# Pool-engine schedule of the expert-row gathers, spread over three slots per attention group

A Trainium2 kernel in raw Bass, reviewed for correctness before it was run.

## The reference

~~~python
import numpy as np
import jax
import jax.numpy as jnp
def _softmax(x, axis=-1):
    return jax.nn.softmax(x, axis=axis)
def _gelu(x):
    return jax.nn.gelu(x, approximate=True)
def _silu(x):
    return jax.nn.silu(x)
def _sigmoid(x):
    return jax.nn.sigmoid(x)
def _layernorm(x, axis=-1, eps=1e-05):
    m = jnp.mean(x, axis=axis, keepdims=True)
    v = jnp.var(x, axis=axis, keepdims=True)
    return (x - m) / jnp.sqrt(v + eps)
def _scatter_add(tgt, idx, src, axis=0):
    return tgt.at[idx].add(src)
def _segment_sum(src, seg, n):
    return jax.ops.segment_sum(src, seg, n)
kernel_name = 'mk_recurrent_d2_jaxref_r8_fd8f37'
def setup_inputs(seed: int=0):
    np.random.seed(seed)
    _w = jnp.asarray
    def _L0_attn_setup():
        import jax, jax.numpy as jnp
        import numpy as np
        DIM = 512
        N_HEADS = 32
        N_KV_HEADS = 8
        HEAD_DIM = DIM // N_HEADS
        N_REP = N_HEADS // N_KV_HEADS
        THETA = 10000.0
        B, S = (4, 128)
        def _rope_cos_sin(seq_len):
            freqs = 1.0 / THETA ** (jnp.arange(0, HEAD_DIM, 2, dtype=jnp.float32) / HEAD_DIM)
            t = jnp.arange(seq_len, dtype=jnp.float32)
            ang = jnp.outer(t, freqs)
            return (jnp.cos(ang), jnp.sin(ang))
        def _apply_rope(x, cos, sin):
            xr = x[..., 0::2]
            xi = x[..., 1::2]
            c = cos[None, :, None, :]
            s = sin[None, :, None, :]
            out_r = xr * c - xi * s
            out_i = xr * s + xi * c
            return jnp.stack([out_r, out_i], axis=-1).reshape(x.shape)
        key = jax.random.key(seed)
        ks = jax.random.split(key, 5)
        sc = 1.0 / np.sqrt(DIM).astype(np.float32)
        x = jax.random.normal(ks[0], (B, S, DIM), jnp.float32)
        wq = jax.random.normal(ks[1], (DIM, N_HEADS * HEAD_DIM), jnp.float32) * sc
        wk = jax.random.normal(ks[2], (DIM, N_KV_HEADS * HEAD_DIM), jnp.float32) * sc
        wv = jax.random.normal(ks[3], (DIM, N_KV_HEADS * HEAD_DIM), jnp.float32) * sc
        wo = jax.random.normal(ks[4], (N_HEADS * HEAD_DIM, DIM), jnp.float32) * sc
        return {'x': x, 'wq': wq, 'wk': wk, 'wv': wv, 'wo': wo}
    _L0_attn_in = _L0_attn_setup()
    def _L0_ffn_setup():
        import jax, jax.numpy as jnp
        import numpy as np
        TOP_K = 2
        key = jax.random.key(seed)
        k0, k1, k2 = jax.random.split(key, 3)
        B, S, D, H, E = (4, 256, 512, 512, 8)
        sc = 1.0 / np.sqrt(D).astype(np.float32)
        x = jax.random.normal(k0, (B, S, D), dtype=jnp.float32)
        W_gate = jax.random.normal(k1, (D, E), dtype=jnp.float32) * sc
        b_gate = jnp.zeros((E,), dtype=jnp.float32)
        W_e = jax.random.normal(k2, (E, D, H), dtype=jnp.float32) * sc
        b_e = jnp.zeros((E, H), dtype=jnp.float32)
        return {'x': x, 'W_gate': W_gate, 'b_gate': b_gate, 'W_e': W_e, 'b_e': b_e}
    _L0_ffn_in = _L0_ffn_setup()
    def _L1_attn_setup():
        import jax, jax.numpy as jnp
        import numpy as np
        N_STATE = 64
        SEQ_L = 512
        BATCH, HCH = (16, 64)
        DT_MIN, DT_MAX = (0.001, 0.1)
        def _make_DPLR_HiPPO(N):
            P = np.sqrt(1 + 2 * np.arange(N))
            A = P[:, None] * P[None, :]
            A = np.tril(A) - np.diag(np.arange(N))
            nhippo = -A
            p = 0.5 * np.sqrt(2 * np.arange(1, N + 1) + 1.0)
            q = 2 * p
            S = nhippo + p[:, None] * q[None, :]
            Lambda, V = np.linalg.eig(S)
            Vc = V.conj().T
            p_t = Vc @ p
            q_t = Vc @ q.conj()
            return (Lambda, p_t, q_t, Vc)
        def _ri(z):
            return np.stack([z.real, z.imag], axis=-1).astype(np.float32)
        def _cplx(x_ri):
            return x_ri[..., 0] + 1j * x_ri[..., 1]
        def _s4_kernel(Lambda, p, q, B, Ct, step, L):
            Omega = jnp.exp(-2j * jnp.pi * (jnp.arange(L) / L))
            g = 2.0 / step * ((1.0 - Omega) / (1.0 + Omega))
            c = 2.0 / (1.0 + Omega)
            denom = g[:, None] - Lambda[None, :]
            cauchy = lambda v: (v[None, :] / denom).sum(-1)
            k00 = cauchy(Ct.conj() * B)
            k01 = cauchy(Ct.conj() * p)
            k10 = cauchy(q.conj() * B)
            k11 = cauchy(q.conj() * p)
            at_roots = c * (k00 - k01 * (1.0 / (1.0 + k11)) * k10)
            return jnp.fft.ifft(at_roots, L).real
        key = jax.random.key(seed)
        k_u, k_ct, k_b, k_d, k_ls = jax.random.split(key, 5)
        Lambda, p, q, Vc = _make_DPLR_HiPPO(N_STATE)
        u = jax.random.normal(k_u, (BATCH, HCH, SEQ_L), dtype=jnp.float32)
        Ct_ri = jax.random.normal(k_ct, (1, N_STATE, 2), dtype=jnp.float32) / np.sqrt(N_STATE)
        Bp = jax.random.normal(k_b, (N_STATE, 1), dtype=jnp.float32) / np.sqrt(N_STATE)
        D = jax.random.uniform(k_d, (1,), dtype=jnp.float32)
        log_step = jax.random.uniform(k_ls, (1,), dtype=jnp.float32, minval=np.log(DT_MIN), maxval=np.log(DT_MAX))
        return {'u': u, 'Lambda_ri': jnp.asarray(_ri(Lambda)), 'p_ri': jnp.asarray(_ri(p)), 'q_ri': jnp.asarray(_ri(q)), 'Vc_ri': jnp.asarray(_ri(Vc)), 'Ct_ri': Ct_ri, 'Bp': Bp, 'D': D, 'log_step': log_step}
    _L1_attn_in = _L1_attn_setup()
    def _L1_ffn_setup():
        import jax, jax.numpy as jnp
        import numpy as np
        BLOCK = 128
        def _dequant(weight, scale_inv):
            O, I = weight.shape
            w = weight.reshape(O // BLOCK, BLOCK, I // BLOCK, BLOCK)
            w = w * scale_inv[:, None, :, None]
            return w.reshape(O, I)
        key = jax.random.key(seed)
        k_x, k_w, k_s, k_b = jax.random.split(key, 4)
        B, S, IN, OUT = (2, 256, 512, 512)
        x = jax.random.normal(k_x, (B, S, IN), dtype=jnp.float32)
        w = jax.random.normal(k_w, (OUT, IN), dtype=jnp.float32) * 0.02
        weight = w.astype(jnp.float8_e4m3fn).astype(jnp.float32)
        weight_scale_inv = jax.random.uniform(k_s, (OUT // BLOCK, IN // BLOCK), dtype=jnp.float32, minval=0.5, maxval=1.5)
        bias = jax.random.normal(k_b, (OUT,), dtype=jnp.float32) * 0.01
        return {'x': x, 'weight': weight, 'weight_scale_inv': weight_scale_inv, 'bias': bias}
    _L1_ffn_in = _L1_ffn_setup()
    _d = {'L0_attn_x': _L0_attn_in['x'], 'L0_attn_wq': _L0_attn_in['wq'], 'L0_attn_wk': _L0_attn_in['wk'], 'L0_attn_wv': _L0_attn_in['wv'], 'L0_attn_wo': _L0_attn_in['wo'], 'L0_ffn_W_gate': _L0_ffn_in['W_gate'], 'L0_ffn_b_gate': _L0_ffn_in['b_gate'], 'L0_ffn_W_e': _L0_ffn_in['W_e'], 'L0_ffn_b_e': _L0_ffn_in['b_e'], 'L1_attn_Lambda_ri': _L1_attn_in['Lambda_ri'], 'L1_attn_p_ri': _L1_attn_in['p_ri'], 'L1_attn_q_ri': _L1_attn_in['q_ri'], 'L1_attn_Vc_ri': _L1_attn_in['Vc_ri'], 'L1_attn_Ct_ri': _L1_attn_in['Ct_ri'], 'L1_attn_Bp': _L1_attn_in['Bp'], 'L1_attn_D': _L1_attn_in['D'], 'L1_attn_log_step': _L1_attn_in['log_step'], 'L1_ffn_weight': _L1_ffn_in['weight'], 'L1_ffn_weight_scale_inv': _L1_ffn_in['weight_scale_inv'], 'L1_ffn_bias': _L1_ffn_in['bias']}
    _x0 = _d['L0_attn_x']
    _d['L0_attn_x'] = jax.random.normal(jax.random.fold_in(jax.random.key(seed), 1), (4, 512, 512), dtype=_x0.dtype)
    del _x0
    return _d
def reference(L0_attn_x, L0_attn_wq, L0_attn_wk, L0_attn_wv, L0_attn_wo, L0_ffn_W_gate, L0_ffn_b_gate, L0_ffn_W_e, L0_ffn_b_e, L1_attn_Lambda_ri, L1_attn_p_ri, L1_attn_q_ri, L1_attn_Vc_ri, L1_attn_Ct_ri, L1_attn_Bp, L1_attn_D, L1_attn_log_step, L1_ffn_weight, L1_ffn_weight_scale_inv, L1_ffn_bias):
    def _L0_attn_ref(x, wq, wk, wv, wo):
        import jax, jax.numpy as jnp
        import numpy as np
        DIM = 512
        N_HEADS = 32
        N_KV_HEADS = 8
        HEAD_DIM = DIM // N_HEADS
        N_REP = N_HEADS // N_KV_HEADS
        THETA = 10000.0
        B, S = (4, 128)
        def _rope_cos_sin(seq_len):
            freqs = 1.0 / THETA ** (jnp.arange(0, HEAD_DIM, 2, dtype=jnp.float32) / HEAD_DIM)
            t = jnp.arange(seq_len, dtype=jnp.float32)
            ang = jnp.outer(t, freqs)
            return (jnp.cos(ang), jnp.sin(ang))
        def _apply_rope(x, cos, sin):
            xr = x[..., 0::2]
            xi = x[..., 1::2]
            c = cos[None, :, None, :]
            s = sin[None, :, None, :]
            out_r = xr * c - xi * s
            out_i = xr * s + xi * c
            return jnp.stack([out_r, out_i], axis=-1).reshape(x.shape)
        bsz, seq_len, _ = x.shape
        q = (x @ wq).reshape(bsz, seq_len, N_HEADS, HEAD_DIM)
        k = (x @ wk).reshape(bsz, seq_len, N_KV_HEADS, HEAD_DIM)
        v = (x @ wv).reshape(bsz, seq_len, N_KV_HEADS, HEAD_DIM)
        cos, sin = _rope_cos_sin(seq_len)
        q = _apply_rope(q, cos, sin)
        k = _apply_rope(k, cos, sin)
        k = jnp.repeat(k, N_REP, axis=2)
        v = jnp.repeat(v, N_REP, axis=2)
        scores = jnp.einsum('bqhd,bkhd->bhqk', q, k) / np.float32(np.sqrt(HEAD_DIM))
        mask = jnp.triu(jnp.full((seq_len, seq_len), -jnp.inf, dtype=scores.dtype), k=1)
        scores = scores + mask
        attn = jax.nn.softmax(scores.astype(jnp.float32), axis=-1).astype(q.dtype)
        out = jnp.einsum('bhqk,bkhd->bqhd', attn, v).reshape(bsz, seq_len, N_HEADS * HEAD_DIM)
        return out @ wo
    def _L0_ffn_ref(x, W_gate, b_gate, W_e, b_e):
        import jax, jax.numpy as jnp
        import numpy as np
        TOP_K = 2
        logits = x @ W_gate + b_gate
        _, top_idx = jax.lax.top_k(logits, TOP_K)
        y_all = jax.nn.relu(jnp.einsum('bsd,edh->bseh', x, W_e) + b_e)
        y = jnp.take_along_axis(y_all, top_idx[..., None], axis=2)
        return y.mean(axis=2)
    def _L1_attn_ref(u, Lambda_ri, p_ri, q_ri, Vc_ri, Ct_ri, Bp, D, log_step):
        import jax, jax.numpy as jnp
        import numpy as np
        N_STATE = 64
        SEQ_L = 512
        BATCH, HCH = (16, 64)
        DT_MIN, DT_MAX = (0.001, 0.1)
        def _make_DPLR_HiPPO(N):
            P = np.sqrt(1 + 2 * np.arange(N))
            A = P[:, None] * P[None, :]
            A = np.tril(A) - np.diag(np.arange(N))
            nhippo = -A
            p = 0.5 * np.sqrt(2 * np.arange(1, N + 1) + 1.0)
            q = 2 * p
            S = nhippo + p[:, None] * q[None, :]
            Lambda, V = np.linalg.eig(S)
            Vc = V.conj().T
            p_t = Vc @ p
            q_t = Vc @ q.conj()
            return (Lambda, p_t, q_t, Vc)
        def _ri(z):
            return np.stack([z.real, z.imag], axis=-1).astype(np.float32)
        def _cplx(x_ri):
            return x_ri[..., 0] + 1j * x_ri[..., 1]
        def _s4_kernel(Lambda, p, q, B, Ct, step, L):
            Omega = jnp.exp(-2j * jnp.pi * (jnp.arange(L) / L))
            g = 2.0 / step * ((1.0 - Omega) / (1.0 + Omega))
            c = 2.0 / (1.0 + Omega)
            denom = g[:, None] - Lambda[None, :]
            cauchy = lambda v: (v[None, :] / denom).sum(-1)
            k00 = cauchy(Ct.conj() * B)
            k01 = cauchy(Ct.conj() * p)
            k10 = cauchy(q.conj() * B)
            k11 = cauchy(q.conj() * p)
            at_roots = c * (k00 - k01 * (1.0 / (1.0 + k11)) * k10)
            return jnp.fft.ifft(at_roots, L).real
        L = u.shape[-1]
        Lambda = _cplx(Lambda_ri)
        p = _cplx(p_ri)
        q = _cplx(q_ri)
        Vc = _cplx(Vc_ri)
        Ct = _cplx(Ct_ri).reshape(-1)
        B = (Vc @ Bp.astype(Vc.dtype)).reshape(-1)
        step = jnp.exp(log_step)[0]
        K = _s4_kernel(Lambda, p, q, B, Ct, step, L).astype(u.dtype)
        n = 2 * L
        y = jnp.fft.irfft(jnp.fft.rfft(u, n=n) * jnp.fft.rfft(K, n=n), n=n)[..., :L]
        return y + D[0] * u
    def _L1_ffn_ref(x, weight, weight_scale_inv, bias):
        import jax, jax.numpy as jnp
        import numpy as np
        BLOCK = 128
        def _dequant(weight, scale_inv):
            O, I = weight.shape
            w = weight.reshape(O // BLOCK, BLOCK, I // BLOCK, BLOCK)
            w = w * scale_inv[:, None, :, None]
            return w.reshape(O, I)
        w_deq = _dequant(weight, weight_scale_inv)
        out = jnp.einsum('bsi,oi->bso', x, w_deq)
        return out + bias
    x = L0_attn_x
    xn = _layernorm(x, axis=-1)
    s = _L0_attn_ref(xn, L0_attn_wq, L0_attn_wk, L0_attn_wv, L0_attn_wo)
    g = _silu(_L0_ffn_ref(xn, L0_ffn_W_gate, L0_ffn_b_gate, L0_ffn_W_e, L0_ffn_b_e))
    x = x + s * g
    xn = _layernorm(x, axis=-1)
    s = _L1_attn_ref(xn, L1_attn_Lambda_ri, L1_attn_p_ri, L1_attn_q_ri, L1_attn_Vc_ri, L1_attn_Ct_ri, L1_attn_Bp, L1_attn_D, L1_attn_log_step)
    g = _silu(_L1_ffn_ref(xn, L1_ffn_weight, L1_ffn_weight_scale_inv, L1_ffn_bias))
    x = x + s * g
    return x
_drawn_inputs = setup_inputs
def setup_inputs(seed=0):
    import zlib
    import numpy as np
    out = dict(_drawn_inputs(seed))
    spreads = {'L0_ffn_b_gate': (0.0, 0.605), 'L0_ffn_b_e': (0.0, 0.8)}
    factors = {'L1_attn_Lambda_ri': 8.0,
     'L1_attn_p_ri': 8.0,
     'L1_attn_q_ri': 8.0,
     'L1_attn_Vc_ri': 8.0,
     'L1_attn_Ct_ri': 8.0,
     'L1_attn_Bp': 8.0,
     'L1_ffn_bias': 8.0}
    for name, (base, spread) in spreads.items():
        noise = np.random.default_rng([zlib.crc32(name.encode()), seed]).standard_normal(out[name].shape)
        drawn = base * np.exp(spread * noise) if base else spread * noise
        out[name] = jnp.asarray(drawn.astype(out[name].dtype))
    for name, factor in factors.items():
        out[name] = (out[name] * factor).astype(out[name].dtype)
    return out
~~~

## The kernel before

This version passed the check below.

Parts that the change does not touch are left out, as marked.

~~~python
from contextlib import ExitStack
import numpy as np
import concourse.bass as bass
from concourse import mybir
from concourse.alu_op_type import AluOpType as ALU
ACT = mybir.ActivationFunctionType
AX = mybir.AxisListType
F32 = mybir.dt.float32
BF16 = mybir.dt.bfloat16
U32 = mybir.dt.uint32
F32R = mybir.dt.float32r
I32 = mybir.dt.int32
P = 128
NB, S, D = 4, 512, 512
KB = D // P
TPB = S // P
NT = NB * TPB
H, HD, KV = 32, 16, 8
R = H // KV
E, TOPK = 8, 2
NS = 64
MT = NT * TOPK + E - 1
MPB = -(-MT // NB)
EPS = 1e-5
NEG = -1.0e30
VW = 32
KVG = 2 * KV * HD + E
NQK = KB + 1
HALF = R // 2
BLOCKS = [(j, t) for j in range(TPB) for t in range(j, TPB)]
PAIRED = [((0, 0), (0, 1)), ((0, 2), (0, 3)), ((2, 2), (2, 3)), ((1, 1), (3, 3)), ((1, 2), (1, 3))]
ORDER = [0, 2, 3, 1]
GAPS = 5
PLAN = ("x" * 13 + "oxooxo" + "x" * 7 + "xooxoo" + "x" * 7 + "xooxoo" + "x" * 6)
SIX, EIGHT = (2, 1, 1, 1, 1), (2, 2, 1, 1, 2)
NONE = (0,) * GAPS
SIZES = [NONE, (0, 0, 0, 2, 2)] + [SIX, EIGHT] * 12 + [SIX, SIX] + [SIX, EIGHT, (2, 2, 1, 1, 0), NONE]
QUARTERS = [SIZES[KV * b:KV * (b + 1)] for b in range(NB)]
def schedule():
    units, tile = [], 0
    token_tile = 0
    for kind in PLAN:
        units.append((kind, tile if kind == "x" else token_tile))
        tile, token_tile = tile + (kind == "x"), token_tile + (kind == "o")
    assert tile == MT
    work, at = {}, 0
    for b in range(NB):
        for h, counts in enumerate(QUARTERS[b]):
            for gap, n in enumerate(counts):
                work[b, h, gap] = [(*divmod(q, KB),) for q in range(at, at + n)]
                at += n
    assert at == KB * len(units)
    return units, work
UNITS, WORK = schedule()
def times_of(k):
    return {UNITS[n][1]: 4 * (b * KV + h) + min(gap, 3) for (b, h, gap), quarters in WORK.items() for n, q in quarters
            if q == k and UNITS[n][0] == "x"}
def ended(b, h, *gaps):
    return [UNITS[n] for gap in gaps for n, k in WORK[b, h, gap] if k == KB - 1]
def turns():
    first, last, at = times_of(0), times_of(KB - 1), {}
    for m in range(MT):
        t = first[m] - 2 + m if m < 2 else max(first[m] - 2, last[m - 2])
        t += -1 if t % 2 == 0 and (m < 2 or t > last[m - 2]) else t % 2 == 0
        assert t < first[m]
        at.setdefault((t // (4 * KV), t // 4 % KV, t % 4 // 2), []).append(m)
    return at
TURNS = turns()
COLS = {}
_at = 0
for _name, _n in (("ident", P), ("mask", S), ("tri", P), ("cos", TPB * 8), ("sin", TPB * 8), ("s4", 16),
                  ("lower", E * E), ("i128", NT), ("i128m", MT + 1), ("tile", MT), ("iota", P), ("tilenum", TOPK * NT), ("part", 1), ("half", 1), ("eps", 1), ("minus", 1), ("sel", E), ("quarter", 1)):
    COLS[_name] = (_at, _at + _n)
    _at += _n
NCONST = _at
def constants():
    c = np.zeros((P, NCONST), np.float32)
    def put(name, a):
        c[:, COLS[name][0]:COLS[name][1]] = np.asarray(a, np.float32).reshape(-1, COLS[name][1] - COLS[name][0])
    p = np.arange(P)
    put("ident", np.eye(P))
    put("mask", np.where(np.arange(S)[None, :] - (S - P) > p[:, None], NEG, 0.0))
    put("tri", p[:, None] < p[None, :])
    freq = (np.float32(1.0) / np.float32(10000.0) ** (np.arange(0, HD, 2, dtype=np.float32) / np.float32(HD))).astype(np.float32)
    angle = (np.arange(S, dtype=np.float32)[:, None] * freq[None, :]).astype(np.float32).astype(np.float64)
    put("cos", np.cos(angle).reshape(TPB, P, 8).transpose(1, 0, 2).reshape(P, -1))
    put("sin", np.sin(angle).reshape(TPB, P, 8).transpose(1, 0, 2).reshape(P, -1))
    theta = 2 * np.pi * np.arange(D) / D
    s4 = np.stack([1 - np.cos(theta), np.sin(theta), (1 + np.cos(theta)) / 2, -np.sin(theta) / 2])
    put("s4", s4.reshape(4, KB, P).transpose(2, 0, 1).reshape(P, -1))
    put("lower", (np.arange(E)[None, :] < np.arange(E)[:, None]).reshape(1, -1))
    put("i128", P * np.arange(NT)[None, :])
    put("tile", np.arange(MT)[None, :])
    put("i128m", P * np.arange(MT + 1)[None, :])
    put("iota", p[None, :])
    put("tilenum", np.arange(TOPK * NT)[None, :] % NT)
    put("part", p)
    put("half", -0.5)
    put("eps", EPS)
    put("minus", -1.0)
    put("quarter", p // 32)
    put("sel", np.arange(E)[None, :] == p[:, None] % 32)
    ang = 2 * np.pi * ((np.arange(D)[:, None] * np.arange(D)[None, :]) % D) / D
    dft = np.stack([np.cos(ang), -np.sin(ang)]) / D
    return c, dft.astype(np.float32)
def due(n):
    return not isinstance(n, int) or n > 0
def nth(b, u):
    return b * (TPB // 2) + u // 2 + 1
def alone(e):
    e.nop(nofuse=True)
def aligned(address):
    return (address + 31) // 32 * 32
class Steps:
    def __init__(self):
        self.base, self.k, self.loop, self.per, self.start = 0, 0, None, 0, 0
    def one(self):
        self.k += 1
        return 1
    def count(self):
        n = self.base + self.k
        assert n > 0
        return n if self.loop is None else (self.loop - self.start) * self.per + n
    def enter(self, loop, per, start=1):
        self.close()
        self.loop, self.per, self.start = loop, per, start
    def leave(self, start, end):
        assert self.k == self.per, (self.k, self.per)
        self.base += self.per * (end - start)
        self.loop, self.k = None, 0
# ... lines 131 to 133 left out
def build(nc, x_d, wq_d, wk_d, wv_d, wo_d, wg_d, bg_d, we_d, be_d, lam_d, p_d, q_d, vct_d, ct_d, bp_d, dd_d,
          step_d, wft_d, sc_d, bf_d, const_d, dft_d, out_d):
    ctx = ExitStack()
    with ctx:
        def sb(name, shape, dt=F32):
            return ctx.enter_context(nc.sbuf_tensor(name, shape, dt))
        def ps(name, shape, dt=F32):
            return ctx.enter_context(nc.psum_tensor(name, shape, dt))
        def sem(name):
            return ctx.enter_context(nc.semaphore(name))
        def sems(name, n):
            return [sem(f"{name}{i}") for i in range(n)]
        xn_d = nc.dram_tensor("xn_rows", [NT * P, D], F32).ap()
        y_d = nc.dram_tensor("expert_rows", [MT * P, D], F32).ap()
        kpad_d = nc.dram_tensor("s4_taps_rows", [P, P + D], F32).ap()
        qk_d = nc.dram_tensor("turned_parts", [NB, 2, NQK * P, S], F32).ap()
# ... lines 150 to 155 left out
        def const(name):
            return cst[:, COLS[name][0]:COLS[name][1]]
        ident = const("ident")
        ident_b = sb("ident_b", [P, P], BF16)
# ... lines 160 to 170 left out
        kt = sb("kt", [P, 2, 2, S], F32R)
        v_tok = sb("v_tok", [P, NB, TPB, KV * HD])
        starts["toep"] = aligned(nc.sbuf_base)
        toep = sb("toep", [P, D])
# ... lines 175 to 178 left out
        slots = sb("slots", [P, TOPK, NT], U32)
        slots_i = sb("slots_i", [P, KB, MT], U32)
        eid_i = sb("eid_i", [1, MT], I32)
        be3 = sb("be3", [P, D], BF16)
        sel_e = sb("sel_e", [P, E, P], BF16)
        inv_step = sb("inv_step", [P, 1])[:, :]
        NAR = 18440
# ... lines 186 to 188 left out
        def take(shape, dt=F32, restart=None):
            if restart is not None:
                used[0] = restart
            n = int(np.prod(shape[1:]))
            words = n if dt in (F32, U32, I32) else (n + 1) // 2
            a = arena[:, used[0]:used[0] + words]
            used[0] += words
            assert used[0] <= NAR, used[0]
            if dt != F32:
                a = a.bitcast(dt)
            names = "abcdef"[:len(shape) - 1]
            if len(shape) > 2:
                a = a.rearrange(f"p ({' '.join(names)}) -> p {' '.join(names)}",
                                **{m: k for m, k in zip(names, shape[1:])})
            return a
        bank = [ps(f"bank{i}", [P, D])[:, :] for i in range(6)]
        bank67 = ps("bank67", [P, 2 * D])
        bank += [bank67[:, 0:D], bank67[:, D:2 * D]]
        qk_turned = bank67[:, 0:NQK * P].rearrange("p (k t) -> p k t", k=NQK)
        def parts(name, shape, space, word):
            return nc.alloc_sbuf_tensor_at(name, shape, F32R, offset=starts[space] + 4 * word)
        a_load = sem("a_load")
        a_wq, a_w = sem("a_wq"), sem("a_w")
# ... lines 212 to 230 left out
        qt_first = parts("qt_first", [P, HALF, S], "s_tok", 2 * NQK * P + 2 * 2 * NQK * 2 * P)
        assert 2 * NQK * P + 2 * 2 * NQK * 2 * P + HALF * S <= NB * TPB * D
        xin = take([P, TPB, D], restart=0)
        xn = take([P, 2, D])
        xh = parts("xh", [P, 2, KB, P], "arena", used[0])
        take([P, 2, KB, P])
        proj_high, proj_low = (parts(name, [P, KB * (D + KVG)], space, word)
                               for name, space, word in (("proj_high", "w_e", (E - E // NB) * KB * D), ("proj_low", "w_proj", 0)))
        assert D + KVG <= E // NB * D
        cut = KB * D
        wq_parts, wkvg_parts = ([w[:, span].rearrange("p (k n) -> p k n", k=KB) for w in (proj_high, proj_low)]
                                for span in (slice(0, cut), slice(cut, None)))
        rt = take([P, 2, 2, D + KV * HD])
        stats = take([P, TPB, 8])
        mv = take([P, TPB, 2])
# ... lines 246 to 268 left out
        RB_AT = 10496 + S + TPB * 2 * R * HD
        assert used[0] <= RB_AT - 2 * D
        xl = parts("xl", [P, 2, KB, P], "arena", RB_AT - 2 * D)
        picks = take([P, TOPK, NT, E], restart=RB_AT)
# ... lines 273 to 280 left out
        slot_p = take([P, TOPK, NT])
        eid_f = take([P, MT])
        compared = arena[:, RB_AT + 2 * NT * E:RB_AT + 2 * NT * E + MT * E]
        of_tile = take([P, TOPK * NT, 2, MT], BF16)
        of_place = take([P, TOPK * NT, P], BF16)
        assert used[0] <= 16640, used[0]
        r_chosen = sem("r_chosen")
        r_count = sem("r_count")
# ... lines 289 to 293 left out
        ahead_of, count_of = bank[4][:, 0:P], bank[4][:, P:P + E]
        of_slot, turned_tokens = bank[4][:, 0:2 * MT], bank[4][:, P:P + KB * MT]
        ON_DVE = TOPK * NT // 2
        def turned_x(b, u):
            return ps_t[0 if isinstance(b, int) and b == NB - 1 else u % 2]
        AHEAD = ((0, 1, 2), (3, 4, 5), (6, 7, 8), (9,))
        block = ctx.enter_context(nc.Block())
        def store_parts(e, b, half):
            e.wait_ge(a_ql, b * TPB + 2 * half + 2)
            dst = qk_d[b].rearrange("c (k p) t -> p c k t", p=P)[:, :, :, 2 * P * half:2 * P * (half + 1)]
            e.dma_start(dst, qk_parts[:, half].bitcast(F32)).then_inc(a_ps[half], 16)
        def sp_a(e):
            e.dma_start(cst[:, :], const_d).then_inc(a_load, 16)
# ... lines 307 to 309 left out
            e.dma_start(wq, wq_d.rearrange("(k p) n -> p k n", p=P)).then_inc(a_wq, 16)
            e.dma_start(wkvg[:, :, 0:KV * HD], wk_d.rearrange("(k p) n -> p k n", p=P)).then_inc(a_w, 16)
            e.dma_start(wkvg[:, :, KV * HD:2 * KV * HD], wv_d.rearrange("(k p) n -> p k n", p=P)).then_inc(a_w, 16)
            e.dma_start(wkvg[:, :, 2 * KV * HD:], wg_d.rearrange("(k p) n -> p k n", p=P)).then_inc(a_w, 16)
            for u in range(2, TPB):
                e.dma_start(xin[:, u, :], x_t[u]).then_inc(a_x[u], 16)
# ... lines 316 to 333 left out
        def dve_a(e, st):
# ... lines 335 to 379 left out
            def moments(b, u):
                e.wait_ge(dve_steps, st.count())
                alone(e)
                v.bn_aggr(mv[:, u, :], stats[:, u, 0:6]).then_inc(a_stat[u % 2], 1)
            def split(w, parts_of_w, before):
                for k in range(KB):
                    e.wait_ge(a_high, before + k + 1)
                    v.tensor_tensor(parts_of_w[1][:, k, :], w[:, k, :], parts_of_w[0][:, k, :].bitcast(F32), ALU.subtract)\
                        .then_inc(a_low, 1)
# ... lines 389 to 394 left out
            def rope(b, u, between=()):
                if due(at := 4 * (nth(b, u) - 1)):
                    e.wait_ge(a_add[u % 2], at)
                for name, w, off, heads, src in (("q", D, 0, H, ps_q), ("k", KV * HD, D, KV, ps_kvg)):
                    e.wait_ge((a_q if name == "q" else a_kvg)[u % 2], nth(b, u))
                    x4 = src[u % 2][:, 0:w].rearrange("p (h d c) -> p h c d", h=heads, c=2)
# ... lines 401 to 411 left out
                e.wait_ge(dve_steps, st.count())
                v.tensor_tensor(logit[:, b * TPB + u, :], ps_kvg[u % 2][:, 2 * KV * HD:KVG], bgb, ALU.add)\
                    .then_inc(a_rope[u % 2], 1)
            def turned_low(b, u):
# ... lines 416 to 502 left out
        def dve_s4(e, st, b, h):
            v = nc.vector
            if not (isinstance(b, int) and b == NB - 1):
                h -= 2
            def tt(out, a, b, op):
# ... lines 508 to 545 left out
            if h == 5:
                v.tensor_copy(sums[:, :, bass.ds(b, 1), :], part_sum.unsqueeze(2)).then_inc(dve_steps, st.one())
                e.wait_ge(dve_steps, st.count())
            if h < 6 or not (isinstance(b, int) and b == NB - 1):
                return
            if h == 7:
                return
            shape = [P, KB, 2]
            h_r, h_i = (tab[:, c].unsqueeze(2).to_broadcast(shape) for c in (2, 3))
# ... lines 555 to 624 left out
        def pool_a(e, st):
            g = nc.gpsimd
            e.wait_ge(a_load, 32)
            def inverse_root(b, u):
# ... lines 629 to 631 left out
                e.wait_ge(pool_steps, st.count())
                g.tensor_tensor(rstd[:, u, :], rstd[:, u, :], const("half"), ALU.pow).then_inc(pool_steps, st.one())
                e.wait_ge(pool_steps, st.count())
                g.tensor_tensor(shift[:, u, :], shift[:, u, :], rstd[:, u, :], ALU.mult).then_inc(a_rstd[u % 2], 1)
# ... lines 636 to 646 left out
            def add(b, u):
# ... lines 648 to 650 left out
                alone(e)
                for w, off, heads, inner in ((D, 0, H, HALF), (KV * HD, D, KV, 1)):
                    xc, xs = (rt[:, u % 2, i, off:off + w].rearrange("p (h r c d) -> p h r c d", h=heads // inner, r=inner, c=2)
                              for i in (0, 1))
# ... lines 655 to 658 left out
            def sequence(b, more):
                for u in range(TPB):
                    if u + 3 < TPB or more:
                        inverse_root(b + (u + 3) // TPB, (u + 3) % TPB)
                    add(b, u)
                    if not due(b) and u >= 2:
                        e.wait_ge(a_add[u % 2], 4 * nth(b, u))
                        bias_parts(e, (0, 1) if u == 2 else (2,))
# ... lines 667 to 681 left out
        def act_a(e):
# ... lines 683 to 700 left out
            def value_columns(b, u):
                e.wait_ge(a_rope[u % 2], nth(b, u))
                nc.scalar.copy(v_tok[:, b, u, :], ps_kvg[u % 2][:, KV * HD:2 * KV * HD]).then_inc(a_v, 1)
            def turned_high(b, u):
                e.wait_ge(a_qt, b * TPB + u + 1)
# ... lines 706 to 714 left out
            def sequence(b, more):
                for u in range(TPB):
# ... lines 717 to 721 left out
                    behind(b, u, 2, turned_high)
                    if not due(b) and u == 1:
                        e.wait_ge(a_w, 48)
                        act_s4_loads(e)
                    if not due(b) and u >= 2:
                        load_expert(e, u - 2)
                    elif isinstance(b, int) and b == NB - 1 and u % 2:
                        load_expert(e, NB + u // 2)
                    elif not isinstance(b, int) and u == 3:
                        x = bass.ds(b + 1, 1)
                        for n in range(KB):
                            e.dma_start(w_e[32 * n:32 * (n + 1), x], we_d[x].rearrange("x (i k r) n -> i r x k n", i=KB, k=KB)[n])\
                             .then_inc(e_load, 16)
                    if not due(b) and u == 3:
                        e.wait_ge(s4_load, 128)
                        nc.scalar.activation(inv_step, log_step, ACT.Exp, scale=-1.0).then_inc(s4_step, 1)
# ... lines 738 to 762 left out
        def pe_a(e):
# ... lines 764 to 779 left out
            def sequence(b, more):
                for u in range(TPB):
                    if not more:
                        e.wait_ge(a_xl[u % 2], nth(b, u))
                    if u + 1 < TPB or more:
# ... lines 785 to 791 left out
                    for w, out, n, signal, first_block in ((wq_parts, ps_q, D, a_q, 0), (wkvg_parts, ps_kvg, KVG, a_kvg, KB)):
                        for k in range(KB):
                            if not due(b) and u == 0:
                                e.wait_ge(a_low, first_block + k + 1)
                            for x, part in ((xh, 0), (xl, 0), (xh, 1)):
# ... lines 797 to 803 left out
                        if signal is a_q:
# ... lines 805 to 808 left out
                            if u >= 2 or due(b):
                                e.wait_ge(a_v, b * TPB + u - 1)
                            if not due(b) and u == 3:
                                pe_s4(e)
            turn(0, 0)
# ... lines 814 to 871 left out
        def dve_tiles(e, st):
            v = nc.vector
            shape = [P, TOPK * NT, MT]
            v.tensor_tensor(of_tile[:, :, 0, :], slot_q.rearrange("p k n -> p (k n)").unsqueeze(2).to_broadcast(shape),
                            const("i128m")[:, 0:MT].unsqueeze(1).to_broadcast(shape), ALU.is_equal).then_inc(dve_steps, st.one())
            e.wait_ge(dve_steps, st.count())
            v.tensor_tensor(of_tile[:, :, 1, :], of_tile[:, :, 0, :], number_b[:, :].unsqueeze(2).to_broadcast(shape), ALU.mult)\
# ... lines 879 to 893 left out
        def dve_tokens(e, st):
            v = nc.vector
            e.wait_ge(r_back, 1)
            v.tensor_scalar(eid_f, of_slot[:, MT:2 * MT], float(P), None, ALU.mult).then_inc(dve_steps, st.one())
            e.wait_ge(dve_steps, st.count())
            v.tensor_tensor(eid_f, eid_f, of_slot[:, 0:MT], ALU.add).then_inc(r_tokens, 1)
        def dve_rows(e, st):
            v = nc.vector
            e.wait_ge(r_turned, 1)
            quarters = compared[:, 0:KB * MT]
            v.tensor_scalar(quarters, turned_tokens, float(KB), None, ALU.mult).then_inc(dve_steps, st.one())
            e.wait_ge(dve_steps, st.count())
# ... lines 906 to 908 left out
        def dve_experts(e, st):
            v = nc.vector
            e.wait_ge(r_slot_rows, 1)
            cmp = compared.rearrange("p (i e) -> p i e", e=E)
            v.tensor_tensor(cmp, end_a.unsqueeze(1).to_broadcast([P, MT, E]), const("tile").unsqueeze(2).to_broadcast([P, MT, E]), ALU.is_le)\
                .then_inc(dve_steps, st.one())
            e.wait_ge(dve_steps, st.count())
# ... lines 916 to 938 left out
        def pe_tokens(e):
            t = nc.tensor
            e.wait_ge(r_tokens, 1)
            for n in range(KB):
                for k in range(KB):
                    i = t.matmul(turned_tokens[32 * k:32 * (k + 1), n * MT:(n + 1) * MT], ident[:, 32 * n:32 * (n + 1)],
                                 eid_f, start=True, stop=True, skip_group_check=True)
            i.then_inc(r_turned, 1)
        qt = parts("qt", [P, 2, 2, HALF, S], "arena", 0)
        take([P, 2, 2, HALF, S], restart=0)
        pt = take([P, 2, len(BLOCKS), HALF, P], restart=4352)
        vb = take([P, TPB, KV, VW])
        NG = KV
        QB = S // 32
        oe = take([P, QB, VW])
        o2 = take([P, QB, 2 * HD])
        PAIRS = NG // 2
        ot = take([P, PAIRS + 1, TPB, P])
        OT_END = used[0]
# ... lines 958 to 991 left out
        NJ = len(BLOCKS)
        ROWS = 3 * HD
        NLD = 2 * 3 * 2
        SELECT_AFTER = [max(n for n in range(NJ) if (j, j) in PAIRED[n // 2]) + 1 for j in range(TPB)]
        VALUES_AFTER = [max(n for n in range(NJ) for t in range(j, TPB) if (j, t) in PAIRED[n // 2]) + 1 for j in range(TPB)]
        VALUES_OF = [max(ORDER.index(j) for j, _ in pair) + 1 for pair in PAIRED]
# ... lines 998 to 1000 left out
        def nth_of(per, b, h, k):
            return b * (NG * per) + (h * per + k)
        def next_group(b, h, n):
            return b + (h + n) // NG, (h + n) % NG
        def s1_bank(b, h, n):
            return S1_BANK[1 if (b, h) == (0, 0) else nth_of(NJ, b, h, n) % 3]
        def s2_bank(b, h, n):
            return S2_BANK[n % 2 if (b, h) == (0, 0) else nth_of(NJ, b, h, n) % 3]
        def load_first(e):
            e.wait_ge(b_init, 4)
            for half in range(2):
                e.wait_ge(a_ps[half], 16)
            q_rows = qk_d[0][:, 0:R * HD, :].rearrange("c (s i r) t -> c s i (r t)", s=2, r=HALF)
            k_rows = qk_d[0][:, D:D + 2 * HD, :].rearrange("c (g i) t -> c i g t", g=2)
# ... lines 1015 to 1019 left out
        def load_stacks(e, b, h):
            e.wait_ge(b_init, 4)
            for half in range(2):
                e.wait_ge(a_ps[half], 16 * (b + 1))
            if due(at := nth_of(NJ, b, h, -2 * NJ)):
                e.wait_ge(b_s2, at)
            if not due(b) and h == 0:
                for par in range(2):
                    e.wait_ge(a_xn[par], NT // 2)
            if not due(b) and h == 2:
                for u in (2, 3):
                    e.wait_ge(a_store[u], 16 * NB)
                for par in range(2):
                    e.wait_ge(a_kvg[par], NT // 2)
            buf = h // 2 % 2
            q_rows = qk_d[b][:, R * HD * h:R * HD * (h + 2), :].rearrange("c (g s i r) t -> c s i g (r t)", g=2, s=2, r=HALF)
            k_rows = qk_d[b][:, D + HD * h:D + HD * (h + 2), :].rearrange("c (g i) t -> c i g t", g=2)
            for s in range(2):
                for piece, (of_q, of_k) in enumerate(((0, 0), (0, 1), (1, 0))):
                    at = 64 * s + HD * piece
                    if (b, h) != (0, 0):
                        e.dma_start(kt[at:at + HD, buf].bitcast(F32), k_rows[of_k]).then_inc(b_ld[buf], 16)
                    e.dma_start(qt[at:at + HD, buf].bitcast(F32).rearrange("i g r t -> i g (r t)"), q_rows[of_q, s]).then_inc(b_ld[buf], 16)
        def maximum_rows(e, b, h, s):
            e.wait_ge(b_me, nth_of(1, b, h, 1))
            at = 64 * s + ROWS
            e.dma_start(qt[at:at + 2, h // 2 % 2, h % 2].bitcast(F32), m_rows[8 * TPB // 2 * s:8 * TPB // 2 * (s + 1), :]).then_inc(b_mr, 16)
        def pool_b(e, st):
            g = nc.gpsimd
            def values(b):
                if due(at := nth_of(4, b, 0, 0)):
                    e.wait_ge(b_pv, at)
                e.wait_ge(a_v, (b + 1) * TPB)
                alone(e)
                g.tensor_copy(vb[:, :, :, 0:HD], v_tok[:, b].rearrange("p t (h d) -> p t h d", h=KV)).then_inc(b_v, 1)
            def select(b, h, j):
                e.wait_ge(b_e, nth_of(NJ, b, h, SELECT_AFTER[j]))
                alone(e)
                diag = pt[:, :, BLOCKS.index((j, j))]
                g.affine_select(out=diag, in_=diag, compare_op=ALU.is_ge, fill=0.0, base=0,
                                pattern=[[0, 2], [0, HALF], [1, P]], channel_multiplier=-1).then_inc(b_sel, 1)
            def gather(m, of_quarters=range(KB)):
                if m > 1:
                    e.wait_ge(m_xt, m - 1)
                else:
                    for u in range(TPB):
                        e.wait_ge(a_store[u], 16 * NB)
                    e.wait_ge(r_slot_rows, 1)
                alone(e)
                for n in of_quarters:
                    e.indirect_dma_start(xg[m % 2][:, n * P:(n + 1) * P], None, xn_q,
                                         bass.IndirectOffsetOnAxis(ap=slots_i[:, n, m:m + 1], axis=0)).then_inc(m_x[m % 2], 16)
            def go(b):
                for h in range(NG):
                    if h == 0 and b > 0:
                        values(b)
                    select(b, h, 0)
                    if (b, h) == (NB - 1, NG - 1):
                        rows(e, 0, 0)
                    before = [m for m in TURNS.get((*next_group(b, h, -1), 1), ()) if m + 2 < MT]
                    for m in before:
                        gather(m + 2, (0, 1))
                    select(b, h, 2)
                    for m in before:
                        gather(m + 2, (2, 3))
                    if (b, h) == (NB - 1, NG - 1):
                        rows(e, 0, 1)
                    select(b, h, 3)
                    select(b, h, 1)
                    if (b, h) == (0, 0):
                        gather(0)
                        gather(1)
                    for m in TURNS.get((b, h, 0), ()):
                        if m + 2 < MT:
                            gather(m + 2)
            values(0)
            for b in range(NB):
                go(b)
            st.close()
        QUERIES_OF = ((3,), (3,), (2, 0), (2, 0), (1, 1))
        LOWEST = -3.0e38
        def first_half(n):
            return (n + 1) % 2, n // 2
        def maxima(e, b, h, n):
            v = nc.vector
            s, kind = first_half(n)
            if n == 0 and due(at := nth_of(1, b, h, 0)):
                e.wait_ge(b_mx, at)
            e.wait_ge(b_s1, nth_of(NJ, b, h, n + 1))
            scores_in = s1_bank(b, h, n)
            at, heads = 0, (0, 1) if kind == 4 else (kind % 2,) * 2
            queries = QUERIES_OF[kind]
            for r, q in zip(heads, queries):
                w = P * (q + 1)
                part = scores_in[:, at:at + w]
                i = v.tensor_tensor_reduce(out=part, in0=part, in1=const("mask")[:, S - w:], scale=1.0, scalar=LOWEST, op0=ALU.add, op1=ALU.max,
                                           accum_out=row_max[:, HALF * s + r, q:q + 1])
                at += w
            i.then_inc(b_m, 1)
        def maxima_parts(e, st, b, h):
            v = nc.vector
            e.wait_ge(b_m, nth_of(NJ, b, h, NJ))
            if due(at := nth_of(1, b, h, 0)):
                e.wait_ge(b_tm, at)
            e.wait_ge(dve_steps, st.count())
            rows = row_max.rearrange("p (s r) t -> p s (r t)", s=2)
            v.tensor_scalar(m_parts[:, :, 0], rows, -1.0, None, ALU.mult).then_inc(dve_steps, st.one())
            e.wait_ge(dve_steps, st.count())
            v.scalar_tensor_tensor(out=m_parts[:, :, 1], in0=rows, scalar=-1.0, in1=m_parts[:, :, 0].bitcast(F32),
                                   op0=ALU.mult, op1=ALU.subtract).then_inc(b_mx, 1)
        def maxima_rows(e, b, h):
            e.wait_ge(b_tm, nth_of(1, b, h, 1))
            if due(at := nth_of(32, b, h, 0)):
                e.wait_ge(b_mr, at)
            nc.vector.tensor_copy(m_rows, S1_BANK[nth_of(NJ, b, h, NJ + 2) % 3][0:2 * 2 * HALF * TPB, 0:P]).then_inc(b_me, 1)
        def dve_b(e, st):
            v = nc.vector
            def rows_of(b, h):
                e.wait_ge(b_pv, nth_of(4, b, h, 4))
                if due(at := nth_of(1, b, h, 0)):
                    e.wait_ge(b_on, at)
                v.transpose(oe.rearrange("p q c -> p (q c)"), bank[4]).then_inc(b_o, 1)
            def normalise(b, h):
                e.wait_ge(b_o, nth_of(1, b, h, 1))
                v.reciprocal(rsum, oe[:, :, HD]).then_inc(dve_steps, st.one())
# ... lines 1145 to 1165 left out
            def go(b):
                for h in range(1 if b == 0 else 0, NG):
                    following = next_group(b, h, 1) if b * NG + h + 1 < NB * NG else None
                    after = next_group(b, h, 2) if b * NG + h + 2 < NB * NG else None
                    for n in range(2, 8):
                        if following:
                            maxima(e, *following, n)
                    if following:
                        for n in (8, 9):
                            maxima(e, *following, n)
                        maxima_parts(e, st, *following)
                    for m in TURNS.get((b, h, 0), ()):
                        expert_x(m)
                    if following:
# ... lines 1180 to 1188 left out
                    if b == 0 and h in (2, 3):
                        numerators(e, st, h - 2)
                    for m in TURNS.get((b, h, 1), ()):
                        expert_x(m)
            finish(0, 0)
# ... lines 1194 to 1207 left out
        def act_b(e):
# ... lines 1209 to 1220 left out
            def go(b):
                for h in range(1 if b == 0 else 0, NG):
# ... lines 1223 to 1231 left out
                    if b * NG + h + 1 < NB * NG:
                        maximum_rows(e, *next_group(b, h, 1), 1)
                    for n in (8, 9):
                        exps(e, b, h, n)
                    results(b, h, 3, 4)
            for b in range(NB):
                go(b)
                if b == 0:
                    for half in range(2):
                        e.wait_ge(a_ps[half], 16 * NB)
            for u in range(2):
                gate(e, 0, u)
        def scores(e, of_first, g1, of_second, g2):
            for n in range(max(len(of_first), len(of_second))):
                if g1 is not None and n < len(of_first):
                    scores_1(e, *g1, of_first[n])
                if g2 is not None and n < len(of_second):
                    scores_2(e, *g2, of_second[n])
        def scores_1(e, b, h, n):
# ... lines 1251 to 1274 left out
        def scores_2(e, b, h, n):
# ... lines 1276 to 1288 left out
            def keys(j):
                return kt[rows, h // 2 % 2, h % 2, j * P:(j + 1) * P]
            if pair[0][0] == pair[1][0]:
                j, q = pair[0]
# ... lines 1293 to 1318 left out
        def pe_b(e):
# ... lines 1320 to 1326 left out
            def expert(m, k):
# ... lines 1328 to 1336 left out
                i = t.matmul(bank[7], xgt[:, m % 2, k * P:(k + 1) * P], w_e[:, ex[m], k, :], start=False, stop=(k == KB - 1))
                if k == 2 and m + 1 < MT:
                    expert_of(m + 1)
                if k == KB - 1:
# ... lines 1341 to 1358 left out
            def go(b):
                for h in range(1 if b == 0 else 0, NG):
                    following = next_group(b, h, 1) if b * NG + h + 1 < NB * NG else None
                    after = next_group(b, h, 2) if b * NG + h + 2 < NB * NG else None
                    scores(e, (2, 3, 4), following, (0, 1, 2), (b, h))
                    quarters(b, h, 0)
# ... lines 1365 to 1380 left out
            for b in range(NB):
                go(b)
            return project
        def sp_b(e):
            def stores(b, h, *gaps):
# ... lines 1386 to 1389 left out
            def go(b):
                for h in range(NG):
                    stores(b, h, 0, 1)
                    if b * NG + h + 1 < NB * NG:
                        maximum_rows(e, *next_group(b, h, 1), 0)
                    stores(b, h, 2)
                    if h % 2 and b * NG + h + 3 < NB * NG:
                        load_stacks(e, *next_group(b, h, 3))
                    stores(b, h, 3, 4)
                    if (b, h) == (NB - 1, 3):
                        e.wait_ge(b_v, NB)
                        for half in range(2):
                            e.wait_ge(a_ps[half], 16 * NB)
                        for c in range(2):
                            e.dma_start(dft[c], dft_d[c].rearrange("(k p) n -> p k n", p=P)).then_inc(c_dft, 16)
# ... lines 1405 to 1410 left out
            load_stacks(e, 0, 2)
            for half in range(2):
                store_parts(e, NB - 1, half)
            for r in range(R):
                for g in range(2):
# ... lines 1416 to 1450 left out
        def sp_c(e):
            e.wait_ge(m_y, MT)
            e.dma_start(w_lin, wft_d.rearrange("(k p) n -> p k n", p=P)).then_inc(c_w, 16)
            e.dma_start(c_bias, bf_d.partition_broadcast(P)).then_inc(c_w, 16)
# ... lines 1455 to 1478 left out
        def rows(e, b, u):
            if not due(b) and not due(u):
                e.wait_ge(m_y, MT)
                for par in range(2):
                    e.wait_ge(m_st[par], 16 * ((MT + 1 - par) // 2))
            if due(at := 32 * b):
                e.wait_ge(c_ga[u], at)
# ... lines 1486 to 1498 left out
        def pool_c(e, st):
            g = nc.gpsimd
            def inverse_root(b, u):
                e.wait_ge(c_stat[u % 2], nth(b, u))
                g.tensor_tensor(c_rstd[:, u, :], c_mv[:, u, 1:2], const("half"), ALU.pow).then_inc(c_root[u % 2], 1)
            for u in range(2):
                more_rows(e, 0, u)
# ... lines 1506 to 1522 left out
        def dve_scale(e):
# ... lines 1524 to 1530 left out
            for par in range(2):
                e.wait_ge(m_st[par], 16 * ((MT + 1 - par) // 2))
            for k in range(KB):
                e.wait_ge(c_ws, k + 1)
# ... lines 1535 to 1666 left out
        def pe_c(e, project):
            t = nc.tensor
            e.wait_ge(m_ye, MT)
            e.wait_ge(b_m, NB * NG * NJ)
            e.wait_ge(b_e, NB * NG * NJ)
# ... lines 1672 to 1738 left out
_INS = ["L0_attn_x", "L0_attn_wq", "L0_attn_wk", "L0_attn_wv", "L0_attn_wo", "L0_ffn_W_gate", "L0_ffn_b_gate",
# ... lines 1740 to 1742 left out
_TURNED = {"L1_attn_Vc_ri": (1, 0, 2), "L1_ffn_weight": (1, 0)}
def kernel(**inputs):
# ... lines 1745 to 1750 left out
    args = [nc.dram_tensor(f"in_{n}", a.shape, mybir.dt.from_np(a.dtype), kind="ExternalInput").ap() for n, a in given]
    out = nc.dram_tensor("out", (NB, S, D), F32, kind="ExternalOutput").ap()
    build(nc, *args, out)
    return run_bass_kernel_spmd(nc, [arrays], core_ids=[0]).results[0]["out"]
~~~

## The change

The indirect gathers that fetch token rows for the expert tiles cost Pool time between the causal selects. The change precomputes at import a table `GATHERS` that queues every tile from tile 2 on as two half gathers of two quarters each. It issues at most one half at each of three points of an attention group: after `select(b, h, 0)`, after `select(b, h, 2)` and at the group's end. No select then sits behind a whole four-quarter gather of a queued tile, and no group issues more than three halves from the table.

~~~diff
--- before.py
+++ after.py
@@ -65,8 +65,22 @@
         assert t < first[m]
         at.setdefault((t // (4 * KV), t // 4 % KV, t % 4 // 2), []).append(m)
     return at
 TURNS = turns()
+def gathers():
+    waiting, at = [], {}
+    for g in range(NB * KV):
+        for slot in range(3):
+            if slot == 0:
+                ready = TURNS.get((*divmod(g - 1, KV), 1), ())
+            else:
+                ready = TURNS.get((*divmod(g, KV), 0), ()) if slot == 2 else ()
+            waiting += [(m + 2, half) for m in ready if m + 2 < MT for half in ((0, 1), (2, 3))]
+            if waiting:
+                at[(*divmod(g, KV), slot)] = waiting.pop(0)
+    assert not waiting
+    return at
+GATHERS = gathers()
 COLS = {}
 _at = 0
 for _name, _n in (("ident", P), ("mask", S), ("tri", P), ("cos", TPB * 8), ("sin", TPB * 8), ("s4", 16),
                   ("lower", E * E), ("i128", NT), ("i128m", MT + 1), ("tile", MT), ("iota", P), ("tilenum", TOPK * NT), ("part", 1), ("half", 1), ("eps", 1), ("minus", 1), ("sel", E), ("quarter", 1)):
@@ -1075,24 +1089,22 @@
                         values(b)
                     select(b, h, 0)
                     if (b, h) == (NB - 1, NG - 1):
                         rows(e, 0, 0)
-                    before = [m for m in TURNS.get((*next_group(b, h, -1), 1), ()) if m + 2 < MT]
-                    for m in before:
-                        gather(m + 2, (0, 1))
+                    next_gather(b, h, 0)
                     select(b, h, 2)
-                    for m in before:
-                        gather(m + 2, (2, 3))
+                    next_gather(b, h, 1)
                     if (b, h) == (NB - 1, NG - 1):
                         rows(e, 0, 1)
                     select(b, h, 3)
                     select(b, h, 1)
                     if (b, h) == (0, 0):
                         gather(0)
                         gather(1)
-                    for m in TURNS.get((b, h, 0), ()):
-                        if m + 2 < MT:
-                            gather(m + 2)
+                    next_gather(b, h, 2)
+            def next_gather(b, h, slot):
+                if (b, h, slot) in GATHERS:
+                    gather(*GATHERS[b, h, slot])
             values(0)
             for b in range(NB):
                 go(b)
             st.close()
~~~

## The check

The check is the build for the chip, then a run in the instruction-level simulator with its race detector on. The run must end, and the outputs must be finite and agree with the reference within bounds. The ways it can end:

A. it passes
B. a data race: two accesses to the same memory (SBUF, PSUM or DRAM) that nothing orders, a PSUM bank conflict among them
C. a semaphore race: a wait that different increments can meet, or an increment or clear that is not ordered with a wait and can change what the wait sees
D. deadlock or hang: instructions wait on each other for ever, whether the build finds the cycle, the simulator stops, or the run times out
E. NaN or inf turns up in an output or on the way
F. wrong values: finite, but they differ from the reference by more than the check allows
G. a read of memory that was never written or still holds another tile's data, or an access out of bounds
H. the build refuses the kernel: no space, an operand or instruction that the hardware rules do not allow, or a check of the builder such as low-precision accumulation
I. the chip stops the program with an error

## The review, before the run

**Python and counts.** `gathers()` uses only names defined above it. `next_gather` is defined after `go` but before `go` is called. `assert not waiting` holds: the queue is empty after group 29. Tiles 2 to 38 each get both halves once, so `m_x[m % 2]` still rises by 64 per tile. Safe.

**Overwriting `xg`.** Each half runs `e.wait_ge(m_xt, m - 1)`, so tile m-2 has been consumed before either half of tile m is written. The queue is FIFO, so halves go out in tile order. Safe against a data race or a mixed semaphore count.

**Indices, dtypes, numerics.** The descriptors and `slots_i` columns are the same, only issued elsewhere. Safe.

**Deadlines: the place of least trust.** The old code issued tile m+2 at the end of the group of turn m (half 0), or in slots 0 and 1 of the next group (half 1). The new code only queues it there. Nothing compares the issue point with the turn that consumes the tile.

Rate: SIX plus EIGHT is 14 quarters in two groups, so a run of x units consumes 7 tiles, or 14 halves, in four groups. Three slots per group give 12. A backlog must build during the first 13 x units.

Worked through, with g = b*KV + h:
- Turns: tile 4 (g3, half 0), 5 (g3, 1), 6 (g4, 0), 7 (g4, 1), 8 (g5, 0), 9 (g6, 0), 10 (g6, 1).
- g1: slot 2 takes 2a.
- g2: 2b, 3a, 3b.
- g3: 4a, 4b, 5a.
- g4: 5b, 6a, 6b.
- g5: 7a, 7b, 8a.
- g6: 8b, 9a, 9b.
- g7: 10a, 10b, 11a.

Tiles 2 to 4 look satisfiable: their selects need exps that PE and ACT can finish before the DVE turn. Tile 5 is turned at the end of DVE's group 3, but 5b sits behind `select` of g4. Tile 7 is turned in g4, yet both its halves sit in g5.

Tile 8 settles it:
- DVE in `go` for g5 reaches `expert_x(8)` in the half-0 loop, right after `maxima_parts(e, st, *following)`. It must wait for all four quarters: `m_x[0]` at 64*5 = 320 for tiles 0, 2, 4, 6, 8.
- 8b is issued only after Pool passes `select(b, h, 0)` of g6. That select waits `b_e >= nth_of(NJ, b, h, SELECT_AFTER[0])` = 10*6 + 2 = 62, the first exps of g6.
- Those exps need `scores_2` of g6, whose stacked operand includes the row maxima. `maximum_rows` for g6 waits `b_me`, which `maxima_rows` signals on DVE.
- `maxima_rows` for g6 belongs to the `if following:` block after the half-0 turn, so DVE cannot reach it while it waits for tile 8.

DVE waits for Pool, Pool for ACT, ACT for PE, PE for the maximum-row DMA, and that DMA for DVE. The Trainium skill's TensorE page says DVE runs strict FIFO, so it cannot step past `expert_x(8)`.

The cycle may close earlier. At tile 5 or 7, PE runs `scores_1` of the following group before `scores_2` of the current one. `scores_1` needs score banks that DVE frees in maxima it issues only after the blocked turn.

The exact waits inside `expert_x` and the place of `maxima_rows` are in omitted lines. The earlier version passed with the race detector on, so a wait on the complete gather must be there. Even without the `maxima_rows` link, tile 10 is turned in g6 while both its halves come after selects of g7. DVE must run maxima for g7 and g8 around that point, so that link alone closes a cycle.

The old placement had no such case: tile 8 went out at the end of g4, tile 10 at the end of g5, and tile 5 in slots 0 and 1 of g3 before its half-1 turn.

No value fault can show first, because the run stops in the first batch.

A 4%, B 1%, C 1%, D 91%, E 0.5%, F 1%, G 0.5%, H 0.5%, I 0.5%.

Forecast: D.

## The result

The version deadlocked.

~~~text
DeadlockException: Deadlock detected!
simulate(): machine quiescent with 23 timeline(s) still parked — deadlock:
  core 0 I-12196: parked on DeviceAcquire { device: Engine { engine: PE, component: WAIT_STAGE }, role: OTHER, parts: DeviceParts { mask: 65535, mode: 0 } }
  core 0 I-1505: parked on SemWait { wait: SyncWait { sync_type: semaphore, id: 190, ant_name: Some("m_x1"), wait_mode: sem_ge_imm, wait_value: Some(256), wait_reg: None }, receive_overhead_ns: 11 }
  core 0 I-261: parked on SemWait { wait: SyncWait { sync_type: semaphore, id: 187, ant_name: Some("m_ye"), wait_mode: sem_ge_imm, wait_value: Some(7), wait_reg: None }, receive_overhead_ns: 0 }
  core 0 I-3885: parked on SemWait { wait: SyncWait { sync_type: semaphore, id: 177, ant_name: Some("b_e"), wait_mode: sem_ge_imm, wait_value: Some(56), wait_reg: None }, receive_overhead_ns: 8 }
  core 0 I-5460: parked on SemWait { wait: SyncWait { sync_type: semaphore, id: 176, ant_name: Some("b_s2"), wait_mode: sem_ge_imm, wait_value: Some(54), wait_reg: None }, receive_overhead_ns: 4 }
  core 0 I-7966: parked on DeviceAcquire { device: Engine { engine: PE, component: WAIT_STAGE }, role: OTHER, parts: DeviceParts { mask: 65535, mode: 0 } }
  core 0 I-7966: parked on SemWait { wait: SyncWait { sync_type: semaphore, id: 174, ant_name: Some("b_m"), wait_mode: sem_ge_imm, wait_value: Some(63), wait_reg: None }, receive_overhead_ns: 29 }
  core 0 I-7967: parked on DeviceAcquire { device: Engine { engine: PE, component: WAIT_STAGE }, role: OTHER, parts: DeviceParts { mask: 65535, mode: 0 } }
  core 0 I-7969: parked on DeviceAcquire { device: Engine { engine: PE, component: WAIT_STAGE }, role: OTHER, parts: DeviceParts { mask: 65535, mode: 0 } }
  core 0 I-7971: parked on DeviceAcquire { device: Engine { engine: PE, component: WAIT_STAGE }, role: OTHER, parts: DeviceParts { mask: 65535, mode: 0 } }
  core 0 I-7972: parked on DeviceAcquire { device: Engine { engine: PE, component: WAIT_STAGE }, role: OTHER, parts: DeviceParts { mask: 65535, mode: 0 } }
  core 0 I-7974: parked on DeviceAcquire { device: Engine { engine: PE, component: WAIT_STAGE }, role: OTHER, parts: DeviceParts { mask: 65535, mode: 0 } }
  core 0 I-7976: parked on DeviceAcquire { device: Engine { engine: PE, component: WAIT_STAGE }, role: OTHER, parts: DeviceParts { mask: 65535, mode: 0 } }
  Core 0: PE waits for DVE, DVE waits for PL, PL waits for ACT, ACT waits for PE.
  The program has branches, so an instruction said to be still to come may never run.
[cut]
~~~

## The repair

A later version passed the same check. Against the failing version:

~~~diff
--- before.py
+++ after.py
@@ -68,21 +68,20 @@
 TURNS = turns()
 def gathers():
     waiting, at = [], {}
     for g in range(NB * KV):
         for slot in range(3):
             if slot == 0:
                 ready = TURNS.get((*divmod(g - 1, KV), 1), ())
             else:
                 ready = TURNS.get((*divmod(g, KV), 0), ()) if slot == 2 else ()
-            waiting += [(m + 2, half) for m in ready if m + 2 < MT for half in ((0, 1), (2, 3))]
-            if waiting:
-                at[(*divmod(g, KV), slot)] = waiting.pop(0)
+            waiting += [(m + 2, n) for m in ready if m + 2 < MT for n in range(KB)]
+            at[(*divmod(g, KV), slot)], waiting = waiting[:3], waiting[3:]
     assert not waiting
     return at
 GATHERS = gathers()
 COLS = {}
 _at = 0
 for _name, _n in (("ident", P), ("mask", S), ("tri", P), ("cos", TPB * 8), ("sin", TPB * 8), ("s4", 16),
                   ("lower", E * E), ("i128", NT), ("i128m", MT + 1), ("tile", MT), ("iota", P), ("tilenum", TOPK * NT), ("part", 1), ("half", 1), ("eps", 1), ("minus", 1), ("sel", E), ("quarter", 1)):
     COLS[_name] = (_at, _at + _n)
     _at += _n
@@ -1096,20 +1095,20 @@
                     if (b, h) == (NB - 1, NG - 1):
                         rows(e, 0, 1)
                     select(b, h, 3)
                     select(b, h, 1)
                     if (b, h) == (0, 0):
                         gather(0)
                         gather(1)
                     next_gather(b, h, 2)
             def next_gather(b, h, slot):
-                if (b, h, slot) in GATHERS:
-                    gather(*GATHERS[b, h, slot])
+                for m, n in GATHERS[b, h, slot]:
+                    gather(m, (n,))
             values(0)
             for b in range(NB):
                 go(b)
             st.close()
         QUERIES_OF = ((3,), (3,), (2, 0), (2, 0), (1, 1))
         LOWEST = -3.0e38
         def first_half(n):
             return (n + 1) % 2, n // 2
         def maxima(e, b, h, n):
~~~

## Why

**The fault.** `gathers()` hands out one half (two quarters) per slot: `at[(*divmod(g, KV), slot)] = waiting.pop(0)`. That is three halves, or six quarters, per group. `SIX` and `EIGHT` consume 14 quarters in two groups, seven per group. The queue falls behind, and nothing compares a half's slot with the turn that needs it; `assert not waiting` looks only at the end of the table.

**Counting** (g = b*KV + h). `turns()` puts tile 5 at g3 half 1, tile 6 at g4 half 0, tile 7 at g4 half 1. `gathers()` then gives:
- g3: 4a, 4b, 5a
- g4: 5b, 6a, 6b
- g5: 7a, 7b, 8a

The old code issued tile 7 in g4, after `select(b, h, 0)` and `select(b, h, 2)`. The new one issues it a whole group later.

**The message.** A tile adds 64 to its `m_x`, so `m_x1` at 256 means tiles 1, 3, 5 and 7 complete. In code order:
- **DVE.** The last loop of `go` for g4 calls `expert_x(7)`. After it, `go` for g5 starts with `maxima(e, *following, n)` for g6 and n = 2, the 63rd `b_m`. DVE is parked before that, at `m_x1` 256, of which 7a brings 224.
- **Pool.** In g5, `next_gather(b, h, 0)` (7a) comes first, then `select(b, h, 2)`, then `next_gather(b, h, 1)` (7b). The select waits `b_e` at 10*5 + 6 = 56, the parked value. 7b is behind it.
- **ACT.** The exps of g5 stand at `b_s2` 54, a block of g5, so `b_e` cannot reach 56.
- **PE.** A wait for `b_m` 63 stands before the `scores_2` work of g5 that ACT needs. `scores` alternates `scores_1` of g6 with `scores_2` of g5.

So PE waits for DVE's maxima, DVE for Pool's 7b, Pool for ACT's exps, ACT for PE. The tool prints the same ring.

Tiles 5 and 6 were late too. Tile 5 is turned at the end of g3, with 5b after `select` of g4 (`b_e` 42). Tile 6 is turned at g4 half 0, with 6b after the last select of g4. DVE got past both. Slot 0 of the next group was still in time after a half-1 turn; slot 1 was not.

**The repair.** Single quarters are queued, and each slot takes three: `waiting[:3], waiting[3:]`. That is nine per group, above the eight that two tiles queue. Counted again:
- g3: slot 0 4.3, 5.0, 5.1; slot 1 5.2, 5.3; slot 2 6.0 to 6.2
- g4: slot 0 6.3, 7.0, 7.1; slot 1 7.2, 7.3; slot 2 8.0 to 8.2

Tile 7 ends in slot 1 of g4, where the old code ended it, behind `b_e` 46. In each of these groups one quarter spills past slot 2. The ring is removed, not hidden: no wait was taken out, and the run passed.

The loop in `next_gather` and `gather(m, (n,))` only carry the new table. They repeat the `m_xt` wait and the `alone(e)` for each quarter. The table now has an entry for every slot, so the `in` test went. These lines do not cure anything by themselves.

**Not settled.** The bodies of `expert_x`, `scores_1` and `exps` are left out. The exact PE call that holds `b_m` 63 cannot be named; its count points to the maxima of g6. The role of the `m_ye` 7 waiter is not shown, and the message is cut. Two whole halves per slot were not run, so rate and quarter grain are not separated by a run.

## On a chip

Yes: the ring is made of the kernel's own semaphore waits on four engines, so the program would stop there on a chip as well. The Trainium skill's page on debugging hangs lists unsatisfiable semaphore waits as a cause of kernel hangs and describes the execution timeout that ends such a run; no chip run is shown.

## The review in hindsight

The review was right, and the step that decided it was comparing supply with demand (12 halves against 14 in four groups), then listing which half each slot of g1 to g7 really issues. That list is exact, tile 7 included: "Tile 7 is turned in g4, yet both its halves sit in g5."

The flaw is in the tile it chose. It wrote "Tile 8 settles it" and closed the ring through the row maxima and a DMA. The run stopped one tile earlier, at tile 7, and the tool's ring has no DMA link. The earlier closing was mentioned ("At tile 5 or 7") through the score banks, but only as a possibility.

Numbers already in the code point to tile 7 first: 7b stands behind `b_e` 56, and DVE's first call in `go` after the turn is the maxima that gives `b_m` 63. The tile 8 ring was not reached, so no run above tests it.

For tile 5 the possibility did not come true: 5b behind `select` of g4 was still in time.

## What to carry to other kernels

When a prefetch is moved from a fixed place into a queue that is drained at a fixed rate, compare the rate with consumption over a steady period, then list issue slot against consuming turn for every item. An assertion that the queue is empty at the end says nothing about deadlines. For each item issued after the consumer's turn, write out the waits that stand before its issue on the issuing engine, and see whether any of them needs work that the consuming engine does only after that turn.
